# A change to a kernel

A Trainium2 kernel in raw Bass. Each change is traced through the code before it is run; then its result is given, and at the end why.

## The inputs

From the reference program:

~~~python
kernel_name = 'mk_gnn_preln_d4_gnn_r32_41b06c'
~~~

The reference program's inputs, by name, type and shape:

~~~text
x: float32 [3125, 96]
src: int32 [103125]
dst: int32 [103125]
edge_attr_64: float32 [103125, 64]
edge_weight: float32 [103125]
L1_gnn_W_e: float32 [256, 96]
L1_gnn_b_e: float32 [96]
L1_gnn_W_n: float32 [256, 96]
L1_gnn_b_n: float32 [96]
L2_gnn_W1: float32 [96, 96]
L2_gnn_b1: float32 [96]
L2_gnn_W2: float32 [96, 96]
L2_gnn_b2: float32 [96]
L2_gnn_gn1_w: float32 [96]
L2_gnn_gn1_b: float32 [96]
L2_gnn_gn1_a: float32 [96]
L2_gnn_gn2_w: float32 [96]
L2_gnn_gn2_b: float32 [96]
L2_gnn_gn2_a: float32 [96]
L3_gnn_W1: float32 [96, 96]
L3_gnn_b1: float32 [96]
L3_gnn_W2: float32 [96, 96]
L3_gnn_b2: float32 [96]
~~~

## The kernel

This version passes the check below. Parts that the changes do not touch are left out, as marked.

~~~python
from contextlib import ExitStack
import concourse.bass as bass
from concourse import mybir
F32, F16, BF16 = mybir.dt.float32, mybir.dt.float16, mybir.dt.bfloat16
I32, I16 = mybir.dt.int32, mybir.dt.int16
ALU = mybir.AluOpType
ACT = mybir.ActivationFunctionType
AX = mybir.AxisListType
P = 128
N, D, E, DE = 3125, 96, 103125, 64
NT = -(-N // P)
NP = NT * P
# ... lines 13 to 28 left out
NS = 135
LONG = 4
NL = -(-NS // LONG)
# ... lines 32 to 52 left out
LOSCALE = 2048.0
HSCALE = 4096.0
NORM_MAX, LN_MAX = 56.0, 9.75
FIRST = 6
# ... lines 57 to 66 left out
    def sem(self, name):
        return self.ctx.enter_context(self.nc.semaphore(f"{self.stage}_{name}"))
class Chain:
    def __init__(self, eng, sem):
        self.eng, self.sem, self.n = eng, sem, 0
# ... lines 72 to 77 left out
        self.eng, self.sem, self.n = eng, sem, 0
# ... lines 79 to 84 left out
def edge_ranges(nc, src_cols, dst_cols, dst_rows, w_cols, tab_d, tabs_d, base_d, row_d, pair_d, key, smod, weight, unscale, CT):
    with ExitStack() as ctx:
# ... lines 87 to 111 left out
        scale = m.sb("scale", [P, 1], I32)
# ... lines 113 to 121 left out
        stepI = m.sb("stepI", [P, NL, 2, LONG], I16)
# ... lines 123 to 173 left out
        def _(act):
            def twice(a, column):
                nc.scalar.activation(pair[:, a, :, :], column.unsqueeze(2).to_broadcast([P, ETK, 2]), ACT.Copy).then_inc(s_part, 1)
            act.wait_ge(s_scale, 1)
            nc.scalar.activation(weight[:, :], weight[:, :], ACT.Copy, scale=scale[:, :].bitcast(F32)).then_inc(s_scaled, 1)
# ... lines 179 to 197 left out
        def _(dve):
# ... lines 199 to 230 left out
            do(nc.vector.tensor_scalar(scale[:, :], bits[:, :], -1.0, float(2 * BIAS + WTOP), ALU.mult, ALU.add))
            do(nc.vector.tensor_scalar(scale[:, :], scale[:, :], MANTISSA, None, ALU.logical_shift_left))
# ... lines 233 to 276 left out
def build_matrices(nc, tab_d, pair_d, key, smod, weight, CT, indeg, spare, later, C_d, W_d):
    NCOL = 3
    HALF = WC // 2
    with ExitStack() as ctx:
# ... lines 281 to 304 left out
        tp = m.ps("tp", [P, 4, 8, P], F16)
# ... lines 306 to 377 left out
        def _(sp):
# ... lines 379 to 386 left out
            def store(j, b):
# ... lines 388 to 400 left out
                sp.dma_start(C_d[bass.ds(j, 1), :, :].rearrange("o p c -> p (o c)"),
# ... lines 402 to 478 left out
        def _(pe):
# ... lines 480 to 507 left out
            def turn(j, b, g):
# ... lines 509 to 512 left out
                for k in range(first, end):
                    mm = pe.transpose(tp[:, g, k - first, :],
# ... lines 515 to 546 left out
        def _(act):
            act.preload_act_table(ACT.Copy)
            def turned(j, g):
                first, end = TG[g]
                act.wait_ge(s_tp, j * len(TG) + g + 1)
                nc.scalar.activation(CT[:, bass.ds(j, 1), first * P:end * P],
                                     tp[:, g, 0:end - first, :].rearrange("p k d -> p (k d)").unsqueeze(1), ACT.Copy,
                                     accum_out=indeg[:, bass.ds(j * len(TG) + g, 1)]).then_inc(s_ct, 1)
            def node_tile(j, b, before):
                act.wait_ge(s_cst[b], (j - b) * 8 + 1)
                for u in range(0, WPT, 2):
                    act.wait_ge(s_built, j * WPT + u + 2 + 2 * GW)
                    both = slice(u % 4, u % 4 + 2)
                    nc.scalar.activation(Cblk[:, b, :, u * WIN:(u + 2) * WIN].rearrange("p k (w d) -> p w k d", w=2),
                                         win[:, both, 0:WC].rearrange("p w (d k) -> p w k d", d=WIN),
                                         ACT.Copy, scale=0.5).then_inc(s_evac, 2)
                    r, done = WSLOT[u // 2], WSLOT[:u // 2].count(WSLOT[u // 2])
                    act.wait_ge(s_wst[r], j * (16 * WSLOT.count(r)) + 16 * done + 1)
                    nc.scalar.activation(Wtwo[r].rearrange("p (w c) -> p w c", w=2), win[:, both, WC:2 * WC],
                                         ACT.Copy).then_inc(s_evac, 2)
                    if before and u % GW == 2:
                        turned(j - 1, u // GW)
# ... lines 569 to 573 left out
            for g in range(len(TG)):
                turned(NT - 1, g)
def propagate(nc, x_in, x, CT, indeg, src_cols, We, be, Wn, bn, ident, first, P_d, Q_d):
# ... lines 577 to 580 left out
    with ExitStack() as ctx:
# ... lines 582 to 604 left out
        tp = m.ps("tp", [P, 512])
# ... lines 606 to 616 left out
        s_pr = m.sem("term_products_done")
# ... lines 618 to 658 left out
        def _(dve):
# ... lines 660 to 662 left out
            def centre(q):
                t = slice(5 * q, 5 * q + 5)
                dve.wait_ge(s_x[min(q, 1)], 64 if q else 16)
                do(nc.vector.tensor_reduce(mean[:, t], x[:, t, :], AX.X, ALU.add))
                do(nc.vector.tensor_scalar(mean[:, t], mean[:, t], 1.0 / D, None, ALU.mult))
                nc.vector.tensor_tensor(h[:, t, :], x[:, t, :], mean[:, t].unsqueeze(2).to_broadcast([P, 5, D]),
                                        ALU.subtract).then_inc(s_xc, 1)
            def variance(q):
                t = slice(5 * q, 5 * q + 5)
                dve.wait_ge(s_xq, q + 1)
                do(nc.vector.tensor_reduce(var[:, t], g[:, t, :], AX.X, ALU.add))
                nc.vector.tensor_scalar(var[:, t], var[:, t], 1.0 / D, LN_EPS, ALU.mult, ALU.add).then_inc(s_var, 1)
# ... lines 675 to 688 left out
            centre(0)
# ... lines 690 to 694 left out
            centre(1)
            variance(0)
            for q in range(5):
                if q + 2 < 5:
                    centre(q + 2)
                first_values(q)
                if q + 1 < 5:
                    variance(q + 1)
# ... lines 703 to 719 left out
            def normal(q):
                t = slice(5 * q, 5 * q + 5)
                dve.wait_ge(s_root, 7 + q)
                do(nc.vector.reciprocal(rstd[:, t], rstd[:, t]))
                do(nc.vector.scalar_tensor_tensor(g[:, t, :], g[:, t, :], 0.0, rstd[:, t].unsqueeze(2).to_broadcast([P, 5, D]),
                                                  ALU.max, ALU.mult))
                dve.sem_inc(s_h, 1)
# ... lines 727 to 729 left out
            def last_step():
                for k in range(STEPS):
# ... lines 732 to 735 left out
                    if k % 5 == 0 and 0 < k < NT:
                        normal(k // 5 - 1)
                    if k == NT + 1:
                        normal(4)
# ... lines 740 to 778 left out
        def _(act):
# ... lines 780 to 790 left out
            def first_high(q):
                t = slice(5 * q, 5 * q + 5)
                act.wait_ge(s_new, q + 1)
                nc.scalar.activation(U[:, 0, t, 0, :], h[:, t, :], ACT.Copy)
                nc.scalar.activation(g[:, t, :], h[:, t, :], ACT.Copy, scale=ALPHA).then_inc(s_hi, 1)
            def first_low(q):
                t = slice(5 * q, 5 * q + 5)
                act.wait_ge(s_d, q + 1)
                nc.scalar.activation(U[:, 0, t, 1, :], h[:, t, :], ACT.Copy, scale=LOSCALE).then_inc(s_u, 5)
# ... lines 800 to 809 left out
            def low(k, n):
                act.wait_ge(s_acc, n + k + 1)
                if n == 0:
                    nc.scalar.activation(dr[:, k:k + 1], acc[:, k % RING, D2:D2 + 1], ACT.Sqrt, scale=2.0)
                nc.scalar.activation(lo[:, k % RING, :], acc[:, k % RING, D:2 * D], ACT.Copy,
                                     scale=1.0 / LOSCALE).then_inc(s_lo, 1)
# ... lines 816 to 819 left out
            def last_step():
                for k in range(STEPS):
# ... lines 822 to 826 left out
                    if 0 <= t < NT:
                        act.wait_ge(s_tp, t + 1)
                        nc.scalar.activation(hT[:, t % 2, :], tp[0:D, 0:P], ACT.Copy).then_inc(s_hT, 1)
                    t = k - PROD
                    if 0 <= t < NT:
                        act.wait_ge(s_pr, t + 1)
                        if t % 5 == 0 and t >= 10:
                            act.wait_ge(s_pst[t // 5 % 2], t // 10 * 16)
                        nc.scalar.activation(Pn[t // 5 % 2][:, t % 5, :], prod[:, t % 2, 0:D2], ACT.Copy).then_inc(s_P, 1)
                    if k == NT + 1:
                        deviation(4)
            def step(nxt, n):
                for k in range(NT + 1):
                    if k < NT:
                        low(k, n)
                        act.wait_ge(s_new, n + k + 6)
                        nc.scalar.activation(U[:, nxt, k, 0, :], v[:, k % RING, :], ACT.Copy).then_inc(s_hi, 1)
                    if k >= 1:
                        act.wait_ge(s_d, n + k + 5)
                        nc.scalar.activation(U[:, nxt, k - 1, 1, :], d[:, (k - 1) % RING, :], ACT.Copy,
                                             scale=LOSCALE).then_inc(s_u, 1)
# ... lines 848 to 853 left out
        def _(pe):
# ... lines 855 to 883 left out
            def last_step(cur):
                for k in range(NT + PROD):
# ... lines 886 to 888 left out
                    if 0 <= t < NT:
# ... lines 890 to 892 left out
                        pe.transpose(tp[0:D, 0:P], g[:, t, :], ident[:, :]).then_inc(s_tp, 1)
                    t = k - PROD
                    if 0 <= t < NT:
# ... lines 896 to 900 left out
                        pe.matmul(prod[:, t % 2, 0:2 * D2], hT[:, t % 2, :],
                                  Wt[:, :, :].rearrange("p s f -> p (s f)"), start=True, stop=True).then_inc(s_pr, 1)
# ... lines 903 to 909 left out
def gated_edges(nc, src_cols, dst_cols, w_cols, attr, We, Wn, tabs_d, base_d, row_d, P_d, Q_d, ident, first_srcs, x, wdeg, C_d, C_first):
    D2 = 2 * D
    DK = DE + QW
    DG = D + 2
    with ExitStack() as ctx:
        m = Scope(nc, ctx, "layer1")
        aggT = m.sb("aggT", [DG, NP], F32)
        dstF = m.sb("dstF", [P, TS], F32)
        dstI = m.sb("dstI", [P, TS], I32)
        near = m.sb("near", [P, TS + 2 * SE], F32)
        ew = m.sb("ew", [P, TS + 2 * SE], F32)
        srcs = m.sb("srcs", [P, TS], I32)
        tab = m.sb("tab", [1, NL, 2 * LONG], I16)
        base = m.sb("base", [P, NS], F32)
        offs = m.sb("offs", [P, NS], F32)
        slots = m.sb("slots", [P, QW], F32)
        strides = m.sb("strides", [P, NP // QW + 1], F32)
        place = m.sb("place", [P, 1], F32)
        count = m.sb("count", [P, NT], F32)
        left = m.sb("left", [DK, LONG, SE * P], F32)
        right = m.sb("right", [DK, LONG, D2], F32)
        leftx = m.sb("leftx", [DK, SE * P], F32)
        rightx = m.sb("rightx", [DK, D2], F32)
        rows = m.sb("rows", [DK, LONG, SE * P], I16)
        R = m.sb("R", [P, LONG, SE, D2], F32)
        hot = m.sb("hot", [P, 2, SE, QW], F32)
        hotx = m.sb("hotx", [P, SE, QW], F32)
        nearx = m.sb("nearx", [P, SE], F32)
        offx = m.sb("offx", [DK, 1], F32)
        z = m.sb("z", [P, 2, SE, D2], F32)
        y = m.sb("y", [P, 2, SE, D2], F32)
        G = m.sb("G", [P, 2, SE, DG], F32)
        zp = [m.ps(f"zp{h}", [P, SE, 256]) for h in range(2)]
        turn = [zp[h][:, :, :].rearrange("p (b u) f -> p b (u f)", u=2) for h in range(2)]
        sums_of = m.ps("acc", [P, 512])
        acc = [sums_of[:, h * QW:(h + 1) * QW] for h in range(2)]
        gate = m.ps("gate", [P, 512])[:, 0:5 * D].rearrange("p (u f) -> p u f", f=D)
        s_tab = m.sem("step_table_loaded")
# ... lines 948 to 953 stand in the diff
        s_R = [m.sem(f"source_terms_gathered{i}") for i in range(LONG)]
        s_taken = m.sem("waits_taken")
        s_hT = m.sem("turned_onehots_made")
        s_z = m.sem("z_summed")
        s_add = m.sem("z_out")
        s_abs = m.sem("magnitudes_made")
        s_e = m.sem("exponentials_made")
        s_l = m.sem("logarithms_made")
        s_ms = m.sem("gate_log_and_message_made")
        s_g = m.sem("gates_made")
        s_G = m.sem("gated_messages_made")
        s_seg = m.sem("step_aggregated")
        s_acc = m.sem("sums_accumulated")
        s_xoff = m.sem("more_targets_offset")
        s_xT = m.sem("more_turned_onehots_made")
        s_xQ = m.sem("more_target_terms_loaded")
        s_xz = m.sem("more_target_terms_added")
        s_xnear = m.sem("more_slots_made")
        s_xhot = m.sem("more_onehots_made")
        s_xseg = m.sem("more_aggregated")
        s_xacc = m.sem("more_accumulated")
        s_whole = m.sem("more_sums_whole")
        s_turn = m.sem("sums_turned")
        s_v = m.sem("dve_chain")
        block = ctx.enter_context(nc.Block())
        why = "edge_ranges bounds the tables"
        def step_base(eng, reg):
            return nc.s_assert_within(eng.snap(reg), 0, N - 1, skip_runtime_bounds_check_because=why)
        def step_ranges(eng, reg):
            return nc.s_assert_within(eng.snap(reg), 1, NP // QW, skip_runtime_bounds_check_because=why)
        def four_steps(eng, bases, counts, turn):
            eng.load(bases + counts, tab[0:1, bass.ds(turn, 1), :])
        def keep_three(eng, past, regs):
            for a, b in zip(past, regs[LONG - 3:]):
                eng.reg_mov(a, b)
        def tiles(s):
            return TAIL if isinstance(s, int) and s == NS - 1 else SE
        def past(b, v):
            return nc.s_assert_within(b + v * QW, 0, N - 1, skip_runtime_bounds_check_because=why)
        @block.sync
        def _(sp):
            bases = [sp.alloc_register(f"sp_base{r}") for r in range(LONG)]
            counts = [sp.alloc_register(f"sp_ranges{r}") for r in range(LONG)]
            held_bases = [sp.alloc_register(f"sp_held_base{r}") for r in range(2)]
            held_counts = [sp.alloc_register(f"sp_held_ranges{r}") for r in range(2)]
            more = sp.alloc_register("sp_more")
            sp.reg_mov(more, 0)
            sp.dma_start(tab[:, :, :], tabs_d).then_inc(s_tab, 16)
            sp.dma_start(srcs[:, :], src_cols[:, 0:TS]).then_inc(s_srcs, 16)
            sp.dma_start(base[:, :], base_d).then_inc(s_dst, 16)
            sp.dma_start(dstI[:, :], dst_cols[:, 0:TS]).then_inc(s_dst, 16)
            for i in range(LONG):
                sp.dma_start(right[0:DE, i, 0:D], We[2 * D:, :]).then_inc(s_wa, 16)
                sp.dma_start(right[0:DE, i, D:], Wn[2 * D:, :]).then_inc(s_wa, 16)
            sp.dma_start(ew[:, 2 * SE:], w_cols[:, 0:TS]).then_inc(s_wa, 16)
            sp.wait_ge(s_tab, 16)
            def loads(j, s):
                two = slice(2 * j, 2 * j + 2)
                edges = bass.ds(s * (SE * P), 2 * SE * P)
                sp.wait_ge(s_z, s + 2)
                sp.sem_inc(s_taken, 1)
                sp.dma_start(rows[DE:DK, two, :].rearrange("p i e -> p (i e)"),
                             row_d[:, edges].to_broadcast([QW, 2 * SE * P])).then_inc(s_pair[j], 16)
                sp.dma_start(left[0:DE, two, :].rearrange("p i e -> p (i e)"), attr[:, edges]).then_inc(s_pair[j], 16)
                for i in range(2 * j, 2 * j + 2):
                    sp.dma_start(right[DE:DK, i, :], Q_d[bass.ds(step_base(sp, bases[i]), QW), :]).then_inc(s_pair[j], 16)
            def more_loads(base, count):
                b = step_base(sp, base)
                n = step_ranges(sp, count)
                with sp.If(n > 1):
                    with sp.Fori(1, n, 1) as v:
                        sp.wait_ge(s_xz, sp.snap(more) + 1)
                        sp.sem_inc(s_taken, 1)
                        sp.reg_add(more, more, 1)
# ... lines 1028 to 1033 stand in the diff
                    more_loads(bases[i], counts[i])
                for i in range(2):
                    sp.reg_mov(held_bases[i], bases[2 + i])
                    sp.reg_mov(held_counts[i], counts[2 + i])
                four_steps(sp, bases, counts, four + 1)
                loads(0, four * LONG + 4)
# ... lines 1040 to 1050 stand in the diff
            nc.gpsimd.iota(place[:, :], pattern=[[0, 1]], base=-DE, channel_multiplier=1, **small).then_inc(s_c, 1)
            nc.gpsimd.iota(slots[:, :], pattern=[[1, QW]], base=0, channel_multiplier=0, **small).then_inc(s_c, 1)
            nc.gpsimd.iota(strides[:, :], pattern=[[QW, NP // QW + 1]], base=0, channel_multiplier=0, **small).then_inc(s_c, 1)
            for s in range(NS):
                i = s % LONG
                if s == 1:
                    pool.wait_ge(s_srcs, 16)
                if s >= LONG - 1:
                    pool.wait_ge(s_ms, s)
                for u in range(tiles(s)):
                    at_u = first_srcs[:, u:u + 1] if s == 0 else srcs[:, s * SE + u:s * SE + u + 1]
                    nc.gpsimd.indirect_dma_start(
                        R[:, i, u, :], None, P_d,
                        bass.IndirectOffsetOnAxis(ap=at_u, axis=0)).then_inc(s_R[i], 16)
        @block.vector
        def _(dve):
            do = Chain(dve, s_v)
            bases = [dve.alloc_register(f"dve_base{r}") for r in range(LONG)]
            counts = [dve.alloc_register(f"dve_ranges{r}") for r in range(LONG)]
            past_bases = [dve.alloc_register(f"dve_past_base{r}") for r in range(3)]
            past_counts = [dve.alloc_register(f"dve_past_ranges{r}") for r in range(3)]
            more_t = dve.alloc_register("dve_more_turned")
            more_a = dve.alloc_register("dve_more_summed")
            dve.reg_mov(more_t, 0)
            dve.reg_mov(more_a, 0)
            def turned(i, s, turn):
                if i % 2 == 0:
                    dve.wait_ge(s_pair[i // 2], turn * 64 + 64)
                nc.vector.tensor_scalar(left[DE:DK, i, :], rows[DE:DK, i, :], offs[DE:DK, bass.ds(s, 1)], None,
                                        ALU.is_equal).then_inc(s_hT, 1)
            def more_turned(i, s, count):
                n = step_ranges(dve, count)
                with dve.If(n > 1):
                    with dve.Fori(1, n, 1) as v:
                        dve.wait_ge(s_xz, dve.snap(more_t) + 1)
                        dve.reg_add(more_t, more_t, 1)
                        nc.vector.tensor_tensor(offx[DE:DK, :], offs[DE:DK, bass.ds(s, 1)], strides[DE:DK, bass.ds(v, 1)],
                                                ALU.add).then_inc(s_xoff, 1)
# ... lines 1089 to 1143 left out
            def step(i, s, turn, last):
# ... lines 1145 to 1158 left out
                if not last:
                    turned((i + 2) % LONG, s + 2, turn + i // 2)
# ... lines 1161 to 1175 left out
            dve.wait_ge(s_wa, 144)
# ... lines 1177 to 1180 left out
            turned(0, 0, 0)
            turned(1, 1, 0)
# ... lines 1183 to 1208 left out
        def _(act):
# ... lines 1210 to 1224 left out
            def softplus(h, s):
                act.wait_ge(s_abs, s + 1)
                n = tiles(s)
                nc.scalar.activation(y[:, h, 0:n, :], y[:, h, 0:n, :], ACT.Exp, scale=-1.0).then_inc(s_e, 1)
# ... lines 1229 to 1242 left out
        def _(pe):
# ... lines 1244 to 1254 left out
            pe.wait_ge(s_wa, 144)
# ... lines 1256 to 1324 left out
def turn_plan():
    slots, turned, out = {}, 0, 0
    for n in range(FIRST, NT):
        for half in range(2):
            ready = 0 if n == FIRST and half == 0 else max(FIRST - 1, n - 2 + half)
            outs = [out] if out < turned and (n, half) != (FIRST + 1, 0) else []
            turn = turned if turned <= ready else None
            slots[n, half] = outs, turn
            out += len(outs)
            turned += turn is not None
    return slots, out
def residual_gcn(nc, x, ident, C_d, C_first, layers):
    slots, last = turn_plan()
    halves = (range(0, NT // 2), range(NT // 2, NT))
    with ExitStack() as ctx:
        m = Scope(nc, ctx, "layer2")
        C = m.sb("C", [P, NT - FIRST, NT, P], F16)
# ... lines 1342 to 1360 left out
        acc = m.ps("acc", [P, FIRST, 512])
        tp = m.ps("tp", [P, 512])
        pr = m.ps("pr", [P, 512])
        first_mean, tot = pr[:, D:2 * D], acc[:, 1, 0:2 * D]
        NL = len(layers)
        PARAMS = 16 * (5 * NL + 2)
        s_par = m.sem("parameters_loaded")
        CG = [(j, min(j + 5, NT)) for j in range(FIRST, NT, 5)]
# ... lines 1369 to 1382 left out
        s_pr = m.sem("products_done")
# ... lines 1384 to 1390 left out
        def piece(q):
            return slice(5 * q, 5 * q + 5)
        @block.sync
        def _(sp):
            for i, (w, b, gw, gb, ga) in enumerate(layers):
                sp.dma_start(W[:, i, :], w).then_inc(s_par, 16)
                for q, vct in enumerate((b, gw, gb, ga)):
                    sp.dma_start(vec[:, i, q, :], vct.rearrange("(o f) -> o f", o=1).to_broadcast([P, D])).then_inc(s_par, 16)
            for c, vct in enumerate(layers[0][2:4]):
                sp.dma_start(col[:, c:c + 1], vct.rearrange("(f o) -> f o", o=1)).then_inc(s_par, 16)
            for q, (first, end) in enumerate(CG):
                for j in range(first, end):
                    sp.dma_start(C[:, j - FIRST, :, :].rearrange("p k d -> p (k d)"), C_d[j, :, :]).then_inc(s_C[q], 16)
        @block.gpsimd
        def _(pool):
            for i in range(NL):
# ... lines 1407 to 1416 left out
        def _(dve):
# ... lines 1418 to 1423 left out
            def centre(q):
                t = piece(q)
                step(nc.vector.tensor_reduce(mean_x[:, t], x[:, t, :], AX.X, ALU.add))
                step(nc.vector.tensor_scalar(mean_x[:, t], mean_x[:, t], 1.0 / D, None, ALU.mult))
                nc.vector.tensor_tensor(h[:, t, :], x[:, t, :], mean_x[:, t].unsqueeze(2).to_broadcast([P, 5, D]),
                                        ALU.subtract).then_inc(s_xc, 1)
            def variance(q):
                t = piece(q)
                dve.wait_ge(s_xq, q + 1)
                step(nc.vector.tensor_reduce(var_x[:, t], cv[:, t, :], AX.X, ALU.add))
                nc.vector.tensor_scalar(var_x[:, t], var_x[:, t], 1.0 / D, LN_EPS, ALU.mult, ALU.add).then_inc(s_var, 1)
            def normal(q):
                t = piece(q)
                dve.wait_ge(s_root, q + 1)
                step(nc.vector.reciprocal(rstd[:, t], rstd[:, t]))
                step(nc.vector.tensor_scalar(rstd[:, t], rstd[:, t], HSCALE, None, ALU.mult))
                nc.vector.scalar_tensor_tensor(h[:, t, :], h[:, t, :], 0.0, rstd[:, t].unsqueeze(2).to_broadcast([P, 5, D]),
                                               ALU.max, ALU.mult).then_inc(s_h, 1)
            def low(i, q):
                t = piece(q)
                dve.wait_ge(s_hi, 5 * i + q + 1)
                nc.vector.tensor_tensor(U[:, t, 1, :], h[:, t, :], U[:, t, 0, :], ALU.subtract).then_inc(s_U, 1)
            def scales():
                dve.wait_ge(s_par, PARAMS)
# ... lines 1448 to 1466 left out
                for i in range(NL):
# ... lines 1468 to 1470 left out
            def whole(i, n):
                dve.wait_ge(s_lo, i * NT + n + 1)
                nc.vector.tensor_tensor(agg[:, n % AB, :], agg[:, n % AB, :], acc[:, n % FIRST, 0:D],
                                        ALU.add).then_inc(s_agg, 1)
            def conv(i, n):
                dve.wait_ge(s_pr, i * NT + n + 1)
# ... lines 1477 to 1484 left out
            def spare(i, q):
                t = piece(q)
# ... lines 1487 to 1508 left out
            def scaled(q):
                t = piece(q)
                step(nc.vector.tensor_tensor(cv[:, t, :], cv[:, t, :], wide(sd), ALU.mult))
            def residual(q):
                t = piece(q)
# ... lines 1514 to 1516 left out
            centre(0)
            centre(1)
            variance(0)
            for q in range(5):
                if q + 2 < 5:
                    centre(q + 2)
                normal(q)
                if q + 1 < 5:
                    variance(q + 1)
                low(0, q)
            scales()
            for i in range(NL):
                for n in range(FIRST):
                    whole(i, n)
                for n in range(FIRST, NT):
# ... lines 1532 to 1542 left out
                if i == 0:
                    scaled(0)
                    residual(0)
                    for q in range(1, 5):
                        scaled(q)
# ... lines 1548 to 1554 left out
        def _(act):
            act.preload_act_table(ACT.Sqrt)
            def squared(q):
                act.wait_ge(s_xc, q + 1)
                nc.scalar.activation(cv[:, piece(q), :], h[:, piece(q), :], ACT.Square).then_inc(s_xq, 1)
            def root(q):
                act.wait_ge(s_var, q + 1)
                nc.scalar.sqrt(stat[:, 2, piece(q)], stat[:, 1, piece(q)]).then_inc(s_root, 1)
            def high(i, q):
                act.wait_ge(s_h, 5 * i + q + 1)
                nc.scalar.activation(U[:, piece(q), 0, :], h[:, piece(q), :], ACT.Copy).then_inc(s_hi, 1)
            def lows(i, n):
# ... lines 1567 to 1569 left out
                nc.scalar.activation(agg[:, n % AB, :], acc[:, n % FIRST, D:2 * D], ACT.Copy).then_inc(s_lo, 1)
            def turned(i, n):
                act.wait_ge(s_tp, i * NT + n + 1)
                if n >= 2:
                    act.wait_ge(s_pr, i * NT + n - 1)
                nc.scalar.activation(hT[:, n % 2, :], tp[0:D, 0:P], ACT.Copy).then_inc(s_hT, 1)
# ... lines 1576 to 1591 left out
            for i in range(NL):
                for n in range(FIRST):
                    lows(i, n)
                for n in range(FIRST, NT):
                    for half in range(2):
                        outs, t = slots[n, half]
                        if t is not None:
                            turned(i, t)
# ... lines 1600 to 1605 left out
                turned(i, NT - 1)
# ... lines 1607 to 1614 left out
        def _(pe):
            def product(j, k):
                block_j = C_first[:, j, k, :] if j < FIRST else C[:, j - FIRST, k, :]
                return pe.matmul(acc[:, j % FIRST, 0:2 * D], block_j, U[:, k, :, :].rearrange("p a f -> p (a f)"),
                                 start=(k == 0), stop=(k == NT - 1))
            def turn(i, n):
# ... lines 1621 to 1623 left out
                pe.transpose(tp[0:D, 0:P], agg[:, n % AB, :], ident[:, :]).then_inc(s_tp, 1)
            def weigh(i, n):
# ... lines 1626 to 1630 left out
                pe.matmul(pr[:, 0:D], hT[:, n % 2, :], W[:, i, :], start=True, stop=True).then_inc(s_pr, 1)
            for i in range(NL):
                for q in range(4):
                    pe.wait_ge(s_U, 5 * i + q + 1)
                    for k in range(5 * q, 5 * q + 5):
                        for j in range(FIRST):
                            product(j, k)
                pe.wait_ge(s_U, 5 * i + 5)
                for j in range(FIRST):
# ... lines 1640 to 1642 left out
                for n in range(FIRST, NT):
                    for half in range(2):
                        outs, t = slots[n, half]
                        if n == FIRST + 1 and half == 0:
# ... lines 1647 to 1652 left out
                        if half == 0:
                            if i == 0:
                                for q, (first, end) in enumerate(CG):
                                    if n == first:
                                        pe.wait_ge(s_C[q], 16 * (end - first))
                            pe.wait_ge(s_agg, i * NT + n - FIRST + 1)
                        for k in halves[half]:
                            mm = product(n, k)
                    mm.then_inc(s_acc, 1)
                for t in range(last, NT - 1):
                    weigh(i, t)
                turn(i, NT - 1)
                weigh(i, NT - 1)
                pe.wait_ge(s_sum, (i + 1) * (NT - 3))
                pe.matmul(tot, ones[:, :], total[:, :, :].rearrange("p a f -> p (a f)"), start=True, stop=False,
                          skip_group_check=True)
                for n, rows in ((NT - 2, P), (NT - 1, LAST)):
                    pe.wait_ge(s_cv, i * NT + n + 1)
                    pe.matmul(tot[:, 0:D], ones[0:rows, :], cv[0:rows, n, :], start=False, stop=(n == NT - 1),
                              skip_group_check=True)
                    pe.wait_ge(s_sq, i * NT + n + 1)
                    mm = pe.matmul(tot[:, D:2 * D], ones[0:rows, :], sq[0:rows, n % SQ, :], start=False, stop=(n == NT - 1),
                                   skip_group_check=True)
                mm.then_inc(s_tot, 1)
def stream_plan(orders, slots):
    holder, last, uses, loads = [None] * slots, [None] * slots, [], []
    for u, j in enumerate(j for order in orders for j in order):
        hit = j in holder
        if not hit:
            s = holder.index(None) if None in holder else min(range(slots), key=lambda q: last[q])
            loads.append((j, s, last[s]))
            holder[s] = j
        s = holder.index(j)
        last[s] = u
        uses.append((j, s, not hit))
    return uses, loads
def weighted_gcn(nc, x, W_d, wdeg, unscale, layers, out):
# ... lines 1690 to 1695 stand in the diff
    uses, loads = stream_plan(orders, RW)
    with ExitStack() as ctx:
        m = Scope(nc, ctx, "layer3")
        ring = m.sb("ring", [P, RW, P, NT], F32)
        turn = m.sb("turn", [P, RT, NT, P], F32)
        h = m.sb("h", [P, NT, D], F32)
        V = m.sb("V", [P, NL, NT, D], F32)
        ident = m.sb("ident", [P, P], F32)
        colno = m.sb("colno", [P, P], F32)
        W = m.sb("W", [D, 2, D], F32)
        bias = m.sb("bias", [P, 2, D], F32)
        stat = m.sb("stat", [P, 3, NT], F32)
        dinv = m.sb("dinv", [P, NT], F32)
        pos = m.sb("pos", [P, NT], F32)
        hT = m.sb("hT", [D, 2, P], F32)
        part = m.sb("part", [P, 2, D], F32)
        ex = m.sb("ex", [P, 5, D], F32)
        tp = m.ps("tp", [P, 4, 512])
        acc = m.ps("acc", [P, 4, 512])
        s_par = m.sem("parameters_loaded")
        s_W = [m.sem(f"W_slot{s}_loaded") for s in range(RW)]
        s_turn = m.sem("W_by_source_tile_first")
        s_turn2 = m.sem("W_by_source_tile_rest")
        s_c = m.sem("iotas_made")
        s_v = m.sem("dve_chain")
        s_var = m.sem("centred_or_root_wanted")
        s_root = m.sem("square_or_root_made")
        WANTED = {step: n + 1 for n, step in enumerate("c0 d c1 v0 c2 v1 c3 v2 c4 v3 v4".split())}
        MADE = {step: n + 1 for n, step in enumerate("q0 d q1 r0 q2 r1 q3 r2 q4 r3 r4".split())}
        s_h = m.sem("h_made")
        s_tp = m.sem("h_turned")
        s_hT = m.sem("turned_h_out")
        s_pr = m.sem("hV_done")
        s_V = m.sem("scaled_made")
        s_acc = m.sem("aggregates_done")
        s_o = m.sem("conv_tiles_made")
        s_exp = m.sem("exponentials_wanted")
# ... lines 1733 to 1744 left out
        def _(sp):
            for i, (w, b) in enumerate(layers):
                sp.dma_start(W[:, i, :], w).then_inc(s_par, 16)
                sp.dma_start(bias[:, i, :], b.rearrange("(o f) -> o f", o=1).to_broadcast([P, D])).then_inc(s_par, 16)
# ... lines 1749 to 1765 left out
        def _(dve):
            do = Chain(dve, s_v)
            mean, var, rstd = stat[:, 0, :], stat[:, 1, :], stat[:, 2, :]
            def centre(q):
                t = slice(5 * q, 5 * q + 5)
                do(nc.vector.tensor_reduce(mean[:, t], x[:, t, :], AX.X, ALU.add))
                do(nc.vector.tensor_scalar(mean[:, t], mean[:, t], 1.0 / D, None, ALU.mult))
                nc.vector.tensor_tensor(h[:, t, :], x[:, t, :], mean[:, t].unsqueeze(2).to_broadcast([P, 5, D]),
                                        ALU.subtract).then_inc(s_var, 1)
            def variance(q):
                t = slice(5 * q, 5 * q + 5)
                dve.wait_ge(s_root, MADE[f"q{q}"])
                do(nc.vector.tensor_reduce(var[:, t], V[:, 0, t, :], AX.X, ALU.add))
                nc.vector.tensor_scalar(var[:, t], var[:, t], 1.0 / D, LN_EPS, ALU.mult, ALU.add).then_inc(s_var, 1)
            def normal(q):
                t = slice(5 * q, 5 * q + 5)
                dve.wait_ge(s_root, MADE[f"r{q}"])
                do(nc.vector.reciprocal(rstd[:, t], rstd[:, t]))
                nc.vector.scalar_tensor_tensor(h[:, t, :], h[:, t, :], 0.0, rstd[:, t].unsqueeze(2).to_broadcast([P, 5, D]),
                                               ALU.max, ALU.mult).then_inc(s_h, 1)
            def log_softmax(g):
                t = group(g)
                top, tot = stat[:, 0, t], stat[:, 1, t]
                do(nc.vector.tensor_reduce(top, h[:, t, :], AX.X, ALU.max))
                do(nc.vector.tensor_tensor(h[:, t, :], h[:, t, :], top.unsqueeze(2).to_broadcast([P, 5, D]), ALU.subtract))
                dve.sem_inc(s_exp, 1)
                do(nc.vector.tensor_tensor(x[:, t, :], x[:, t, :], h[:, t, :], ALU.add))
                dve.wait_ge(s_e, 2 * g + 1)
                do(nc.vector.tensor_reduce(tot, ex[:, :, :], AX.X, ALU.add))
                dve.sem_inc(s_exp, 1)
                dve.wait_ge(s_e, 2 * g + 2)
                nc.vector.tensor_tensor(x[:, t, :], x[:, t, :], stat[:, 2, t].unsqueeze(2).to_broadcast([P, 5, D]),
                                        ALU.subtract).then_inc(s_fin, 1)
            def by_source(u):
                j, s, load = uses[u]
                if load:
                    dve.wait_ge(s_W[s], landed[u])
                if u >= RT:
                    dve.wait_ge(s_acc, u - RT + 1)
                nc.vector.tensor_copy(turn[:, u % RT, KA:, :],
# ... lines 1806 to 1812 stand in the diff
                    one.then_inc(s_turn2, 1)
            centre(0)
            dve.wait_ge(s_c, 2)
            do(nc.vector.tensor_tensor(ident[:, :], ident[:, :], colno[:, :], ALU.is_equal))
            do(nc.vector.tensor_scalar(dinv[:, :], wdeg[:, :], 1.0, None, ALU.add))
            do(nc.vector.tensor_scalar(pos[:, :], dinv[:, :], 0.0, None, ALU.is_gt))
            do(nc.vector.tensor_scalar(dinv[:, :], dinv[:, :], 1e-30, None, ALU.max))
            dve.sem_inc(s_var, 1)
            centre(1)
            dve.wait_ge(s_root, MADE["d"])
            do(nc.vector.reciprocal(dinv[:, :], dinv[:, :]))
            do(nc.vector.tensor_tensor(dinv[:, :], dinv[:, :], pos[:, :], ALU.mult))
            def scaled(i, k):
# ... lines 1826 to 1855 stand in the diff
                base = i * NT
                for n, j in enumerate(orders[i]):
                    dve.wait_ge(s_acc, base + n + 1)
                    if base + n + RT < NL * NT:
                        by_source(base + n + RT)
                    if n == 0:
                        dve.wait_ge(s_V, base + NT)
                    do(nc.vector.scalar_tensor_tensor(part[:, n % 2, :], acc[:, n % 4, 0:D], unscale[:, :], V[:, i, j, :],
                                                      ALU.mult, ALU.add))
                    nc.vector.scalar_tensor_tensor(h[:, j, :], part[:, n % 2, :], dinv[:, j:j + 1], bias[:, i, :],
                                                   ALU.mult, ALU.add).then_inc(s_o, 1)
                    if i == 0 and n >= TURN + 1:
                        scaled(1, n - TURN - 1)
                    if i == 1 and n % 5 == 4:
                        dve.wait_ge(s_o, base + n + 1)
                        log_softmax(n // 5)
                if i == 0:
                    for k in range(NT - TURN - 1, NT):
                        scaled(1, k)
# ... lines 1875 to 1880 stand in the diff
                nc.scalar.activation(V[:, 0, t, :], h[:, t, :], ACT.Square).then_inc(s_root, 1)
            def root(q):
                t = slice(5 * q, 5 * q + 5)
                act.wait_ge(s_var, WANTED[f"v{q}"])
                nc.scalar.sqrt(stat[:, 2, t], stat[:, 1, t]).then_inc(s_root, 1)
            def by_source(u):
                j, s, load = uses[u]
                if load:
                    act.wait_ge(s_W[s], landed[u])
                if u >= RT:
                    act.wait_ge(s_acc, u - RT + 1)
                nc.scalar.activation(turn[:, u % RT, 0:KA, :], ring[:, s, :, 0:KA].rearrange("p d k -> p k d"),
                                     ACT.Copy).then_inc(s_turn, 1)
            def piece(u, k):
                j, s, load = uses[u]
# ... lines 1896 to 1902 stand in the diff
                nc.scalar.activation(hT[:, k % 2, :], tp[0:D, k % 4, 0:P], ACT.Copy if i == 0 else ACT.Relu).then_inc(s_hT, 1)
            squared(0)
            act.wait_ge(s_var, WANTED["d"])
            nc.scalar.sqrt(dinv[:, :], dinv[:, :]).then_inc(s_root, 1)
            squared(1)
# ... lines 1908 to 1925 stand in the diff
                for n in range(NT):
                    if i == 0 and n >= TURN:
                        turned(1, n - TURN)
                    if i * NT + n + RT < NL * NT:
                        by_source(i * NT + n + RT)
                    if i == 1 and n % 5 == 4:
                        g = n // 5
                        act.wait_ge(s_exp, 2 * g + 1)
                        nc.scalar.activation(ex[:, :, :], h[:, group(g), :], ACT.Exp).then_inc(s_e, 1)
                        act.wait_ge(s_exp, 2 * g + 2)
                        nc.scalar.activation(stat[:, 2, group(g)], stat[:, 1, group(g)], ACT.Ln).then_inc(s_e, 1)
                if i == 0:
                    for k in range(NT - TURN, NT):
                        turned(1, k)
        @block.tensor
        def _(pe):
            pe.wait_ge(s_par, 16 * 2 * NL)
            def turned(i, k):
                if k >= 4:
                    pe.wait_ge(s_V, i * NT + k - 3)
                if i == 1:
                    pe.wait_ge(s_o, k + 1)
                pe.transpose(tp[0:D, k % 4, 0:P], h[:, k, :], ident[:, :]).then_inc(s_tp, 1)
            def product(i, k):
                pe.wait_ge(s_hT, i * NT + k + 1)
                pe.matmul(tp[:, k % 4, P:P + D], hT[:, k % 2, :], W[:, i, :], start=True, stop=True).then_inc(s_pr, 1)
            for k in range(NT + 1):
                if k < NT:
                    pe.wait_ge(s_h, k // 5 + 1)
                    turned(0, k)
                if k >= 1:
                    product(0, k - 1)
            for i in range(NL):
                base = i * NT
                for n in range(NT):
                    if base + n >= 4:
                        pe.wait_ge(s_o, base + n - 3)
                    pe.wait_ge(s_turn, base + n + 1)
                    pe.wait_ge(s_turn2, base + n + 1)
                    for k in range(NT):
                        if n == 0:
                            pe.wait_ge(s_V, base + k + 1)
                        mm = pe.matmul(acc[:, n % 4, 0:D], turn[:, (base + n) % RT, k, :], V[:, i, k, :],
                                       start=(k == 0), stop=(k == NT - 1))
                    mm.then_inc(s_acc, 1)
                    if i == 0 and n >= TURN:
                        turned(1, n - TURN)
                    if i == 0 and n >= TURN + 1:
                        product(1, n - TURN - 1)
                if i == 0:
                    for k in range(NT - TURN, NT + 1):
                        if k < NT:
                            turned(1, k)
                        product(1, k - 1)
def gnn(nc, x, src_cols, dst_cols, dst_rows, attr, w_cols, We, be, Wn, bn, W1, b1, W2, b2,
# ... lines 1981 to 1983 left out
    tabs_d = nc.dram_tensor("step_table", [1, NL, 2 * LONG], I16, kind="Internal").ap()
    base_d = nc.dram_tensor("step_bases", [P, NS], F32, kind="Internal").ap()
    Q_d = nc.dram_tensor("target_terms", [NP, 2 * D], F32, kind="Internal").ap()
    C_d = nc.dram_tensor("C_blocks", [NT, P, NP], F16, kind="Internal").ap()
# ... lines 1988 to 1990 left out
    with ExitStack() as outer:
# ... lines 1992 to 1996 left out
        with ExitStack() as inner:
# ... lines 1998 to 2000 left out
            with ExitStack() as ctx:
# ... lines 2002 to 2006 left out
                build_matrices(nc, tab_d, pair_d, key, smod, weight, CT, indeg, xs, ident, C_d, W_d)
            propagate(nc, x, xs, CT, indeg, src_cols, We, be, Wn, bn, ident, first, P_d, Q_d)
        wdeg = o.sb("wdeg", [P, NT], F32)
        with ExitStack() as inner:
            C_first = Scope(nc, inner, "graph").sb("C_first", [P, FIRST, NT, P], F16)
            gated_edges(nc, src_cols, dst_cols, w_cols, attr, We, Wn, tabs_d, base_d, row_d, P_d, Q_d, ident, first, xs, wdeg, C_d, C_first)
            residual_gcn(nc, xs, ident, C_d, C_first, ((W1, b1, g1w, g1b, g1a), (W2, b2, g2w, g2b, g2a)))
# ... lines 2014 to 2050 left out
~~~

## The check

Each version is built for the chip and then run in the instruction-level simulator with its race detector on. The run must end, and the outputs must be finite and agree with the reference within bounds. A version can fail by a data race, a semaphore race, a deadlock, NaN or inf, wrong values, a read of memory that it has not written, or a refusal by the build. The simulator fills memory that was never written with NaN and refuses most reads of bytes that still belong to an earlier tile.

## Change 1, to the kernel above

~~~diff
--- before.py
+++ after.py
@@ -948,6 +948,7 @@
         s_srcs = m.sem("sources_loaded")
         s_dst = m.sem("targets_loaded")
         s_wa = m.sem("weights_loaded")
+        s_first = m.sem("first_blocks_loaded")
         s_c = m.sem("iotas_made")
         s_init = m.sem("buffers_set")
         s_pair = [m.sem(f"two_steps_loaded{j}") for j in range(2)]
@@ -1028,6 +1029,8 @@
                         sp.dma_start(rightx[DE:DK, :], Q_d[bass.ds(past(b, v), QW), :]).then_inc(s_xQ, 16)
             four_steps(sp, bases, counts, 0)
             loads(0, 0)
+            for j in range(FIRST):
+                sp.dma_start(C_first[:, j, :, :].rearrange("p k d -> p (k d)"), C_d[j, :, :]).then_inc(s_first, 16)
             with sp.Fori(0, NL - 1) as four:
                 loads(1, four * LONG + 2)
                 for i in range(2):
@@ -1040,11 +1043,9 @@
                 for i in range(2):
                     more_loads(held_bases[i], held_counts[i])
             loads(1, (NL - 1) * LONG + 2)
-            for j in range(FIRST):
-                sp.dma_start(C_first[:, j, :, :].rearrange("p k d -> p (k d)"), C_d[j, :, :]).then_inc(s_wa, 16)
             for i in range(NS - (NL - 1) * LONG):
                 more_loads(bases[i], counts[i])
-            sp.wait_ge(s_wa, 16 * (2 * LONG + 1 + FIRST))
+            sp.wait_ge(s_first, 16 * FIRST)
         @block.gpsimd
         def _(pool):
             small = dict(allow_small_or_imprecise_dtypes=True)
@@ -1690,6 +1691,7 @@
     RW = 9
     RT = 3
     KA = 16
+    K0 = 8
     TURN = 2
     NL = len(layers)
     orders = (list(range(NT)), list(range(NT))[::-1])
@@ -1806,7 +1808,7 @@
                                       ring[:, s, :, KA:].rearrange("p d k -> p k d")).then_inc(s_turn2, 1)
             def piece(u, k):
                 j, s, load = uses[u]
-                if k == KA:
+                if k == K0:
                     dve.wait_ge(s_W[s], landed[u])
                 one = nc.vector.tensor_copy(turn[:, u % RT, k, :], ring[:, s, :, k])
                 if k == NT - 1:
@@ -1826,30 +1828,16 @@
                 dve.wait_ge(s_pr, i * NT + k + 1)
                 nc.vector.tensor_scalar(V[:, i, k, :], tp[:, k % 4, P:P + D], dinv[:, k:k + 1], None,
                                         ALU.mult).then_inc(s_V, 1)
-            dve.wait_ge(s_par, 16 * 2 * NL)
             variance(0)
             normal(0)
-            centre(2)
-            variance(1)
-            normal(1)
-            centre(3)
-            for k in range(0, 5):
-                scaled(0, k)
-            variance(2)
-            normal(2)
-            centre(4)
-            for k in range(5, 10):
-                scaled(0, k)
-            variance(3)
-            normal(3)
-            for k in range(10, 15):
-                scaled(0, k)
-            variance(4)
-            normal(4)
-            for k in range(15, NT):
-                scaled(0, k)
-                if k >= KA:
-                    piece(0, k)
+            for q in range(1, 5):
+                if q + 1 < 5:
+                    centre(q + 1)
+                variance(q)
+                normal(q)
+            for k in range(K0, NT):
+                piece(0, k)
+            dve.wait_ge(s_par, 16 * 2 * NL)
             for u in range(1, RT):
                 by_source(u)
             for i in range(NL):
@@ -1875,6 +1863,9 @@
         @block.scalar
         def _(act):
             act.preload_act_table(ACT.Sqrt)
+            def scaled(k):
+                act.wait_ge(s_pr, k + 1)
+                nc.scalar.activation(V[:, 0, k, :], tp[:, k % 4, P:P + D], ACT.Copy, scale=dinv[:, k:k + 1]).then_inc(s_V, 1)
             def squared(q):
                 t = slice(5 * q, 5 * q + 5)
                 act.wait_ge(s_var, WANTED[f"c{q}"])
@@ -1896,7 +1887,7 @@
                 if k == 0:
                     act.wait_ge(s_W[s], landed[u])
                 one = nc.scalar.activation(turn[:, u % RT, k, :], ring[:, s, :, k], ACT.Copy)
-                if k == KA - 1:
+                if k == K0 - 1:
                     one.then_inc(s_turn, 1)
             def turned(i, k):
                 act.wait_ge(s_tp, i * NT + k + 1)
@@ -1908,18 +1899,21 @@
             root(0)
             squared(2)
             root(1)
-            for k in range(NT):
-                turned(0, k)
-                if k >= NT - KA:
-                    piece(0, k - (NT - KA))
-                if k == 4:
+            for k in range(NT + 1):
+                if k < NT:
+                    turned(0, k)
+                if k > 0:
+                    scaled(k - 1)
+                if k == 1:
                     squared(3)
                     root(2)
-                if k == 9:
+                if k == 5:
                     squared(4)
                     root(3)
-                if k == 14:
+                if k == 9:
                     root(4)
+                if k >= NT - K0 and k < NT:
+                    piece(0, k - (NT - K0))
             for u in range(1, RT):
                 by_source(u)
             for i in range(NL):
~~~

### Trace

1. The hunks, in order.
 - gated_edges: new semaphore `s_first`.
 - gated_edges SP: six loads of `C_first[:, j]` from `C_d[j]` move from after the `Fori` to just after `loads(0, 0)`. They count on `s_first` instead of `s_wa`, and the final wait becomes `s_first >= 96`.
 - weighted_gcn: `K0 = 8`.
 - DVE `piece` takes its ring wait at `k == K0`.
 - DVE prologue: the `s_par` wait moves down, all `scaled(0, k)` go, and `piece(0, k)` runs for 8..24.
 - ACT: new `scaled(k)` writes `V[:, 0, k, :]` from `tp[:, k % 4, P:P + D]` and increments `s_V`.
 - ACT `piece` increments `s_turn` at k = 7.
 - ACT loop: 26 trips with `scaled(k - 1)`; squares and roots move to k = 1, 5, 9; pieces run at k = 17..24.

2. `s_wa` arithmetic. The remaining increments are 4 x 2 + 1 = 9 loads, 144 in all. DVE and PE both have `wait_ge(s_wa, 144)`, so every one of them is awaited although SP's old final wait of 16 * 15 = 240 is gone. The 144 waits now equal the full total, which is tighter than before. `s_first` gets 6 x 16 = 96 and the only printed wait asks for 96, so no partial count is relied on.

3. Do the early loads write bytes in use? `C_first` is allocated in the enclosing `inner` scope before gated_edges is called, so its bytes are disjoint from gated_edges' own tiles. Earlier tenants (CT and the like) belong to scopes closed before it, with earlier blocks. gated_edges already overwrites freed space with its own first loads. `C_d` is written in build_matrices, two blocks earlier; the lines that await its last stores are left out. No printed line in gated_edges touches `C_d` or `C_first` except these loads. The reader in residual_gcn comes after SP's wait at 96. Each load is 6400 contiguous bytes per partition, far from the 65,535 descriptor limit.

4. Numbering of `s_var` and `s_root` after reordering. DVE increments `s_var` in this order: c0, d, c1, v0, then c2 v1, c3 v2, c4 v3, v4. That is exactly WANTED. ACT increments `s_root` q0 d q1 r0 q2 r1, then at k = 1 q3 r2, at k = 5 q4 r3, at k = 9 r4. That is exactly MADE.

5. Can the prologue lock up? PE trip k does `wait_ge(s_h, k // 5 + 1)`, transpose k (with `s_V >= k - 3` once k >= 4), then product k - 1 after `s_hT >= k`.
 - ACT k = 0: `turned(0, 0)` needs h from normal(0), which needs r0, made before the loop.
 - ACT k = 1: `turned(0, 1)`, then `scaled(0)` needs `s_pr >= 1`; product 0 is issued after transpose 1 and needs `s_hT >= 1`, given. Then `squared(3)` needs c3, which DVE issues after normal(1) (r1 is pre-loop), and `root(2)` needs v2, which needs q2, pre-loop.
 - ACT k = 5: transpose 5 needs `s_h >= 2` (normal(1)) and `s_V >= 2`, given by scaled(0) and scaled(1). `squared(4)` needs c4, issued after normal(2), which needs r2 from k = 1. `root(3)` needs v3, which needs q3, also from k = 1.
 - ACT k = 9: transpose 9 is in the second group. `root(4)` needs v4, after normal(3) and q4, both fed by k = 5. `scaled(8)` needs product 8, issued after transpose 9, which does not need group 2.
 - ACT k = 10: transpose 10 needs `s_h >= 3`, available through r2. Groups 3 and 4 follow from r3 and r4.
 - ACT k = 25: no transpose; `scaled(24)` needs product 24, issued on PE's trip 25 after `s_hT >= 25`, met at k = 24.
 DVE no longer waits directly on PE in this stretch, only through ACT, and in the steps above no cycle appears.

6. V as scratch: `squared(q)` writes `V[:, 0, 5q:5q+5]`, read by DVE `variance(q)`. Can `scaled(k)` overwrite it too soon? `s_pr >= k + 1` implies product k, hence `s_hT`, hence transpose k, hence `s_h >= k // 5 + 1`, hence normal(q), issued after variance(q)'s reduce, which goes through the chained `do`. So the reduction is complete. squared(3) writes 15..19 at k = 1 and squared(4) writes 20..24 at k = 5; scaled tiles at those times are below 5. No overlap.

7. `dinv` as ACT's scale pointer: the final DVE writes are `do(reciprocal)` and `do(tensor_tensor ... pos)`, both before variance(0). The same chain through `s_h >= 1`, PE and `s_pr >= 1` orders them before `scaled(0)`. A [P, 1] fp32 SBUF pointer scale on `ACT.Copy` already occurs in edge_ranges; ScalarE may read PSUM, and V is fp32 in SBUF. The value is `tp * dinv`, the former product.

8. PSUM banks of tp. ACT `scaled(k - 1)` reads bank (k - 1) % 4 after product k - 1. PE next writes that bank in transpose k + 3, behind `s_V >= k`, which is that read's completion. Product k - 1 writes the bank after ACT's hT copy of it. In layer 1, transposes 0..3 carry no `s_V` wait; however PE's n = 0 loop reached `s_V >= 25` first, covering tile 24 in bank 0. hT reuse: transpose k follows product k - 2 in PE order, and TensorE matmuls complete in program order, so `s_tp >= k + 1` frees hT[k % 2].

9. `s_V` now has two incrementing engines. Could increments mix? ACT supplies 1..25. DVE supplies 26..50 from `scaled(1, ...)`, first at n = 3, after DVE's `if n == 0: dve.wait_ge(s_V, base + NT)` at 25. PE's waits up to 25 also precede the layer-1 products that make `s_pr >= 26`. Increments and waits are ordered. That same DVE wait closes the read of `V[:, 0, j, :]` in `scalar_tensor_tensor`, which is now data from another engine.

10. turn slot 0: ACT writes columns 0..7 (k = 17..24 minus 17), DVE writes 8..24. All 25 are covered, none twice. ACT's `one.then_inc` fires at 7, DVE's at 24; both engines are strict FIFO. PE waits for both at 1. ACT waits for the ring at k = 0, DVE at K0 = 8, its first piece. For u = 3, ACT rewrites columns 0..15 of slot 0, including DVE's 8..15. It first waits `s_acc >= 1`, and PE's tile 0 followed `s_turn2 >= 1`, so that overwrite is ordered. The SP lines that refill the ring are left out; slot 0's use still ends with one increment on each semaphore.

11. Removed `s_par` position: bias is read by DVE only in the aggregation loop, after the moved wait of 16 * 4 = 64. PE holds its own `s_par` wait for W, and the ACT path needs neither directly.

12. Weighing: no printed place yields a fault. The riskiest new access is ACT's write of `V[:, 0, k, :]` beside DVE's layer-1 increments and DVE's read; it is closed by `dve.wait_ge(s_V, base + NT)` and by the `s_h` to `s_pr` chain. What remains is unseen code around C_d's completion and the ring loads. The forecast is a pass.

Verdict before the run: it passes the check (chance of passing: 90 in 100).

### Result

The version passed the check. It also gave the right result on a Trainium2 chip.

## Why change 1 passed

A near version failed with a semaphore race:

~~~text
SemaphoreRace: PE (I-18493) waits for semaphore $171 layer1_weights_loaded >= 144, which can be met by SP (I-14419) (incremented it to 16), SP (I-14420) (incremented it to 32), SP (I-14421) (incremented it to 48), SP (I-14422) (incremented it to 64), SP (I-14423) (incremented it to 80), SP (I-14424) (incremented it to 96), SP (I-14425) (incremented it to 112), SP (I-14426) (incremented it to 128), SP (I-14427) (incremented it to 144) and also by SP (I-14425) (incremented it to 112), SP (I-14426) (incremented it to 128), SP (I-14427) (incremented it to 144), SP (I-14448) (incremented it to 160), SP (I-14449) (incremented it to 176), SP (I-14450) (incremented it to 192), SP (I-14451) (incremen [cut]
~~~

From that version to this one:

~~~diff
--- before.py
+++ after.py
@@ -1031,5 +1031,5 @@
             loads(0, 0)
             for j in range(FIRST):
-                sp.dma_start(C_first[:, j, :, :].rearrange("p k d -> p (k d)"), C_d[j, :, :]).then_inc(s_wa, 16)
+                sp.dma_start(C_first[:, j, :, :].rearrange("p k d -> p (k d)"), C_d[j, :, :]).then_inc(s_first, 16)
             with sp.Fori(0, NL - 1) as four:
                 loads(1, four * LONG + 2)
@@ -1046,5 +1046,5 @@
             for i in range(NS - (NL - 1) * LONG):
                 more_loads(bases[i], counts[i])
-            sp.wait_ge(s_wa, 16 * (2 * LONG + 1 + FIRST))
+            sp.wait_ge(s_first, 16 * FIRST)
         @block.gpsimd
         def _(pool):
~~~

The easiest place to break is the early issue of the six `C_first` loads. DVE and PE both run `wait_ge(s_wa, 144)`. Nine weight loads feed `s_wa`: 4 x 2 for `right` plus one for `ew`, and 9 x 16 = 144. Six more loads on the same semaphore could raise it to 240.

In the near version they did count on `s_wa`. The message says that PE's wait for 144 can be met by SP (I-14419) to (I-14427), and also by a set that holds (I-14448) to (I-14450), which take the count to 160, 176 and 192. Those later ids are likely the moved `C_first` loads, since the message names no buffers. Their increments could stand in for a weight load that has not landed.

`.then_inc(s_first, 16)` prevents this: 144 is again the full total of `s_wa`, and `sp.wait_ge(s_first, 16 * FIRST)` waits for all 96. In the earlier passing kernel the loads also used `s_wa`, but stood after the `Fori`, behind the `s_z` waits of `loads`. Those likely held them back until the 144 waits had passed; the `s_z` increments are left out.

The rule comes from the message. The Trainium skill's DMA page supports it: increments of transfers in flight together on one semaphore can fill a count early.

The trace in hindsight. The forecast was right. Step 2 decided it: nine loads make 144, the six moved loads make 96 on their own semaphore, and each wait asks for its full total.

Step 2 did not spell out what would follow if the early loads stayed on `s_wa`; the near version's message supplies that.

Step 3 rested on left-out lines for the completion of the `C_d` stores, and step 10 for the ring refill. The pass in the simulator settles both there, and the chip gave the right result. Steps 4 and 5, recounted, match `WANTED` and `MADE`, and steps 8 and 9 hold at their boundaries.

To carry over. When DMA loads are moved ahead of a wait on the semaphore they increment, recount everything that can be in flight at that wait; if the wait no longer asks for the full total, an early load that is ordered neither after the wait nor after the increments it counts can stand in for a missing one, and a separate semaphore keeps the counts apart.
